# A change to a kernel

A Trainium2 kernel in raw Bass. Each change is traced through the code before it is run; then its result is given, and at the end why.

## The kernel

This version passes the check below. Parts that the changes do not touch are left out, as marked.

~~~python
from contextlib import ExitStack
import concourse.bass as bass
from concourse import mybir
F32 = mybir.dt.float32
F32R = mybir.dt.float32r
I32 = mybir.dt.int32
ALU = mybir.AluOpType
ACT = mybir.ActivationFunctionType
AX_X = mybir.AxisListType.X
BATCH, CHANNELS, IMAGE = 32, 3, 224
GRID = 14
PATCH = IMAGE // GRID
PATCH_DIM = CHANNELS * PATCH * PATCH
PATCHES = GRID * GRID
TXT, DIM = 128, 192
HEADS, HEAD_DIM = 12, 16
EXPERTS, INNER = 3, 384
# ... lines 18 to 24 left out
P = 128
H = 64
KT = PATCH_DIM // P
FIRST = 2
ROW_TILES = -(-(BATCH - FIRST) * PATCHES // P)
OPENING_TILES = 6
DOUBLE_TURNS = 12
TILES = 3
# ... lines 33 to 36 left out
COLS2 = REAL2 + 1
COLS = 2 * P + COLS2
COLS1 = COLS - P
TILE_AT = [0, P, 2 * P]
TILE_COLS = [P, P, COLS2]
QK = 2 * DIM
REST = DIM - P
WIDE = DIM + REST
BLOCKS = DIM // H
PAIRS = HEADS // 2
GROUP = 4
GROUPS = HEADS // GROUP
# ... lines 49 to 53 left out
P_MID = COLS + COLS2
P_COLS = P_MID + COLS1
W_QKV, W_PROJ = 0, 3 * DIM
W_ROWS = 4 * DIM
R_COLS = EXPERTS + EXPERTS % 2
CHUNKS = INNER // P
# ... lines 60 to 68 stand in the diff
VALUE_BANK = [2, 3, 0]
KEEP_BANK = [6, 7, 2, 3, 6, 7]
XT_BANK, YT_BANK, EMBED_BANK, ROUTER_BANK, ROUTE_BANK, PROJ_BANK, DOWN_BANK = 6, 6, 2, 0, 7, 0, 4
# ... lines 72 to 79 left out
        self.sem, self.per_batch = sem, per_batch
    def at(self, batch, count):
        return self.per_batch * batch + count
def later(batch):
    return not (isinstance(batch, int) and batch == 0)
def build(nc, kept_rows, kept_weights, xp, x_first, txt, w_tok, bias, w_a, w_b, w_ffn, w_route, w_down, b_router, rot_cos, rot_sin,
          mask, identity, out):
    with ExitStack() as ctx:
        def sb(name, shape, dt=F32):
            return ctx.enter_context(nc.sbuf_tensor(name, shape, dt))
        def under(name, shape, *others):
            with nc.sbuf_tensor(name, shape, F32) as first:
                pass
            return first, *(sb(other, like, dt) for other, like, dt in others)
        def signal(name, per_batch):
            return Signal(ctx.enter_context(nc.semaphore(name)), per_batch)
        def f32(view):
            return view.bitcast(F32)
# ... lines 98 to 109 left out
        wf = sb("wf", [P, UNITS, BLOCKS, 2, P], F32R)
        wr = sb("wr", [P, BLOCKS, R_COLS], F32R)
        raw_down, w_down_lo = under("raw_down", [P, UNITS, P], ("w_down_lo", [P, UNITS, P], F32R))
        w_down_hi = sb("w_down_hi", [P, UNITS, P], F32R)
# ... lines 114 to 120 stand in the diff
        rstd = sb("rstd", [P, 4, TILES])
        rows = sb("rows", [P, TILES, BLOCKS, 2, H])
        xt = sb("xt", [P, 4, COLS], F32R)
        rms = sb("rms", [P, 4, TILES * 2 * HEADS])
        rotated = sb("rotated", [P, TILES * 2 * HEADS, HEAD_DIM])
        crossed = sb("crossed", [P, TILES * 2 * HEADS, HEAD_DIM // 2])
        v_ones = sb("v_ones", [P, 2, TILES, HEADS // 2, SLOT])
# ... lines 128 to 137 stand in the diff
        h1 = sb("h1", [P, TILES, DIM])
        stats2 = sb("stats2", [P, TILES, 6])
        mean_var2 = sb("mean_var2", [P, TILES, 2])
        rstd2 = sb("rstd2", [P, 4, TILES])
        xt2 = sb("xt2", [P, BLOCKS, 2, COLS], F32R)
        route_e = sb("route_e", [P, TILES * P])
        route = sb("route", [P, 8, TILES, EXPERTS])
        tanh_g = sb("tanh_g", [P, 2, COLS])
# ... lines 146 to 152 stand in the diff
        warm = sb("warm", [P, TILES])
        first_bias = squares[:].rearrange("p a b -> p (a b)")[:, 0:QK].rearrange("p (t d) -> p t d", t=2)
        wide = rows[:].rearrange("p t b a d -> p t (b a d)")[:, :, 0:WIDE]
        ps = ctx.enter_context(nc.psum_tensor("ps", [P, 8, 512], F32))
# ... lines 157 to 162 left out
        s_step = [ctx.enter_context(nc.semaphore(f"patch_step_{j}_loaded")) for j in range(2)]
# ... lines 164 to 170 left out
        s_ffn = [ctx.enter_context(nc.semaphore(f"raw_ffn_{j}_loaded")) for j in range(SPLIT_PARTS)]
# ... lines 172 to 178 left out
        s_down_low = ctx.enter_context(nc.semaphore("down_low"))
# ... lines 180 to 184 left out
        stored = signal("stored", 32)
        o_copied = signal("o_copied", 16)
# ... lines 187 to 193 stand in the diff
        qkv_done = signal("qkv_done", TILES)
        qk_turned = signal("qk_turned", 2 * GROUPS)
        score_done = signal("score_done", 2 * PAIRS)
        value_done = signal("value_done", GROUPS)
# ... lines 198 to 200 left out
        n2_turned = signal("n2_turned", BLOCKS)
        unit_done = signal("unit_done", UNITS)
        down_done = signal("down_done", 2)
# ... lines 204 to 212 left out
        qt_kept = signal("qt_kept", GROUPS)
        exp_done = signal("exp_done", 2 * PAIRS)
        y_kept = signal("y_kept", GROUPS)
        yt_hi = signal("yt_hi", 2)
        n2_applied = signal("n2_applied", TILES)
        xt2_hi = signal("xt2_hi", BLOCKS)
        route_exp = signal("route_exp", 1)
# ... lines 220 to 227 stand in the diff
        n1_moments = signal("n1_moments", 1)
        n1_root = signal("n1_root", 3)
# ... lines 230 to 236 left out
        kt_kept = signal("kt_kept", GROUPS)
# ... lines 238 to 240 left out
        h1_ready = signal("h1_ready", 1)
# ... lines 242 to 244 left out
        xt2_lo = signal("xt2_lo", BLOCKS)
        route_seen = signal("route_seen", 1)
        gate_used = signal("gate_used", UNITS)
        h_ready = signal("h_ready", UNITS)
# ... lines 249 to 255 left out
        def shaped(view, dims, offset=0):
            return bass.AP(view.tensor, view.offset + offset, [list(view.ap[0]), *dims])
        def split_part(t, high):
            q_at, k_at = (0, 2) if high else (2, 0)
            return shaped(qk_split[:], [[2 * DIM + k_at - q_at, 2], [4, DIM // 2], [1, 2]], 2 * t * 2 * DIM + q_at)
        def rotated_part(t):
            return shaped(rotated[:], [[DIM, 2], [2, DIM // 2], [1, 2]], t * QK)
# ... lines 263 to 268 stand in the diff
        raw_a, raw_b = raw[:, 0:W_ROWS], raw[:, W_ROWS:2 * W_ROWS]
        raw_r = raw[:, 2 * W_ROWS:2 * W_ROWS + BLOCKS * R_COLS].rearrange("p (b c) -> p b c", c=R_COLS)
        in_ht = shaped(ht[:], [[BLOCKS * P, SPLIT_AT[3]], [P, BLOCKS], [1, P]])
        raw_f = [in_ht[:, SPLIT_AT[j]:SPLIT_AT[j + 1]] for j in range(3)]
        raw_f += [shaped(spare[:], [[BLOCKS * P, 1], [P, BLOCKS], [1, P]]) for spare in (tanh_g, gated)]
        x1_at = 2 * W_ROWS + BLOCKS * R_COLS
# ... lines 275 to 277 left out
        start_h = (residual, h0)
        raw_rest = shaped(weight_cols[:], [[REST, UNITS], [1, REST]])
# ... lines 280 to 286 stand in the diff
            turn(1, at, 1, True, True, True, True, True)
            with engine.Fori(0, DOUBLE_TURNS) as j:
# ... lines 289 to 293 left out
            for i in range(single + left, BATCH + 1):
                turn(i, ROW_TILES, 0, i < BATCH, i + 2 < BATCH, i + 1 < BATCH, i < BATCH, True)
        @block.sync
        def _(sp):
# ... lines 298 to 321 left out
            sp.dma_start(raw_down[:], w_down[:, 0:UNITS * P].rearrange("p (k c) -> p k c", c=P)).then_inc(s_down, 16)
            sp.dma_start(raw_rest, w_down[:, UNITS * P:UNITS * DIM].rearrange("p (k c) -> p k c", c=REST)).then_inc(s_down, 16)
# ... lines 324 to 327 left out
            def load_hidden(b, stored):
                sp.wait_ge(n1_applied.sem, n1_applied.at(b - 1, 1))
                sp.wait_ge(res_copied.sem, res_copied.at(b - 2, 16))
                sp.wait_ge(rows_stored.sem, rows_stored.at(stored - 1, 16))
# ... lines 332 to 349 left out
                    double_k(m)
            def store_out(b):
# ... lines 352 to 372 stand in the diff
                    sp.wait_ge(hidden_loaded.sem, hidden_loaded.at(b1 - FIRST, 32))
                    sp.wait_ge(txt_loaded.sem, txt_loaded.at(b1 - 1, 32))
# ... lines 375 to 377 left out
                if L:
                    for g in range(GROUPS):
                        double_group(g, b1, g > 0)
                if N:
                    store_rows(at, N)
            def double_all(b):
                for g in range(GROUPS):
# ... lines 385 to 390 left out
            sp.wait_ge(h1_ready.sem, h1_ready.at(0, 1))
# ... lines 392 to 395 left out
            store_rows(2, 2, second_rows)
            double_all(1)
# ... lines 398 to 403 stand in the diff
                return nc.tensor.matmul(dst, lhs, rhs, start=first, stop=last)
            def turned(dst, src, n):
# ... lines 406 to 408 left out
            def split_by_rows(dst, act_t, cols, w0, w1):
                w = slice(w0, w1)
                dst = dst[0:cols.stop - cols.start]
                mm(dst, act_t[:, 0, cols], wa_hi[:, w], True, False)
                mm(dst, act_t[:, 0, cols], wa_lo[:, w], False, False)
                mm(dst, act_t[:, 1, cols], wa_hi[:, w], False, False)
                mm(dst, act_t[:, 2, cols], wb[:, w], False, False)
                return mm(dst, act_t[:, 3, cols], wb[:, w], False, True)
# ... lines 417 to 421 left out
            def embed_first(x, bank):
                for t, n in enumerate((P, SEEN1)):
                    for j in range(KT):
                        last = mm(ps[0:n, bank, t * DIM:(t + 1) * DIM], x[:, j, t * P:t * P + n],
                                  w_tok_s[:, j, :], j == 0, j == KT - 1)
                last.then_inc(s_first_embedded, 1)
            def embed_tile(t, x, bank):
                for j in range(KT):
                    last = mm(ps[:, bank, t * DIM:(t + 1) * DIM], x[:, t, j, :], w_tok_s[:, j, :], j == 0, j == KT - 1)
# ... lines 431 to 435 left out
            def unit(k, b, at, D, A):
                if k == 0:
                    pe.wait_ge(xt2_hi.sem, xt2_hi.at(b, BLOCKS))
                    pe.wait_ge(xt2_lo.sem, xt2_lo.at(b, BLOCKS))
# ... lines 440 to 447 left out
                elif k == 2:
                    if A:
                        pe.wait_ge(qt_kept.sem, qt_kept.at(b + 1, GROUPS))
                    pe.wait_ge(route_seen.sem, route_seen.at(b, 1))
                else:
                    pe.wait_ge(h_ready.sem, h_ready.at(b, k - 2))
# ... lines 454 to 489 left out
            def value(g, b, F):
                if g == 0:
                    pe.wait_ge(v_kept.sem, v_kept.at(b, TILES))
                    if F:
                        pe.wait_ge(h_ready.sem, h_ready.at(b - 1, UNITS - 2))
# ... lines 495 to 505 left out
            def norm1_turn(b, F, bank=XT_BANK):
                pe.wait_ge(n1_applied.sem, n1_applied.at(b, 1))
                if F:
                    pe.wait_ge(h_ready.sem, h_ready.at(b - 2, UNITS))
                for half in range(2):
                    turn_wide(half, wide, bank, n1_turned)
            def y_to_rows(b):
                pe.wait_ge(y_kept.sem, y_kept.at(b, GROUPS))
# ... lines 514 to 527 left out
            def y_to_cols(b, F, bank=YT_BANK):
                pe.wait_ge(y_ready.sem, y_ready.at(b, 1))
                if F:
                    pe.wait_ge(h_ready.sem, h_ready.at(b - 1, UNITS))
# ... lines 532 to 550 left out
            def qk_turn(n, b, at, N):
                if n == 2 and N:
                    pe.wait_ge(rows_added.sem, rows_added.at(at, N))
                elif n == 3:
                    pe.wait_ge(xt2_lo.sem, xt2_lo.at(b - 1, 1))
                elif n == 4:
                    pe.wait_ge(qt_kept.sem, qt_kept.at(b, 1))
                elif n == 5:
                    pe.wait_ge(kt_kept.sem, kt_kept.at(b, 1))
                qk_group(n, KEEP_BANK[n])
            def qk_tile(n, t, bank):
                c, at = TILE_COLS[t], (2 * t + n % 2) * PAIRS + n // 2 * 2
                x = qk_split[0:c, at:at + 2].rearrange("p h d s b -> p (h d s b)")
# ... lines 564 to 575 left out
            def router(b):
                pe.wait_ge(xt2_hi.sem, xt2_hi.at(b, BLOCKS))
                pe.wait_ge(xt2_lo.sem, xt2_lo.at(b, BLOCKS))
                for j in range(BLOCKS):
                    for x in range(2):
                        last = mm(ps[0:R_COLS, ROUTER_BANK, 0:COLS], wr[:, j, :], xt2[:, j, x, :],
                                  j + x == 0, j + x == BLOCKS)
                last.then_inc(router_done.sem, 1)
            def route_turn(b, A):
                pe.wait_ge(route_exp.sem, route_exp.at(b, 1))
                if A:
                    pe.wait_ge(kt_kept.sem, kt_kept.at(b + 1, GROUPS))
                for t in range(TILES):
                    last = mm(ps[:, ROUTE_BANK, t * P:t * P + R_COLS], route_e[0:H, t * P:(t + 1) * P], ident[0:H, 0:R_COLS],
                              True, True)
                last.then_inc(route_turned.sem, 1)
            def weights_turn(b):
# ... lines 593 to 620 stand in the diff
                pe.wait_ge(out_kept.sem, out_kept.at(b, 1))
                for t in range(TILES):
                    for a in range(2):
                        at = (2 * (t % 2) + a) * P
                        last = turned(ps[0:TILE_COLS[t], DOWN_BANK + t // 2, at:at + P], out_cols[:, a, tile_cols(t)], P)
                last.then_inc(out_turned.sem, 1)
            def turn(i, at, N, D, T, L, A, F):
                b0, b1, b2, b3 = i + 2, i + 1, i, i - 1
                for k in range(UNITS):
                    if k == WEIGHTS_UNIT:
                        weights_turn(b3)
                    unit(k, b3, at, D, A)
                    if k == 0:
                        route_turn(b3, A)
                    if A:
                        score(k, b2, F)
                if A:
                    for g in range(GROUPS):
                        value(g, b2, F)
                if L:
                    norm1_turn(b1, F)
                if A:
                    y_to_rows(b2)
                down_main(range(0, 1), b3, A)
                if L:
                    for t in range(TILES):
                        project_qkv(t, b1, A)
                    pe.wait_ge(v_kept.sem, v_kept.at(b1, 1))
                if A:
                    y_to_cols(b2, F)
                down_main(range(1, 5), b3, A)
                if A and L:
                    pe.wait_ge(v_kept.sem, v_kept.at(b1, 2))
                if A:
                    project_y(b2)
                if N:
                    pe.wait_ge(v_kept.sem, v_kept.at(b1, 3))
                    embed(at, N)
                down_main(range(5, 9), b3, A)
                down_rest(range(0, 6), b3, A)
                if A:
                    norm2_turn(b2)
                down_main(range(9, UNITS), b3, A)
# ... lines 664 to 674 stand in the diff
                    pe.wait_ge(qt_kept.sem, qt_kept.at(b, 1))
                elif n == 5:
# ... lines 677 to 698 left out
            for n in range(2, 2 * GROUPS):
# ... lines 700 to 706 left out
            for n in range(2 * PAIRS):
                start_score(n)
                if n == 0:
                    pe.wait_ge(s_step[1], 32)
                    pe.wait_ge(qt_kept.sem, qt_kept.at(0, GROUPS))
# ... lines 712 to 728 left out
            for n in range(4, 2 * GROUPS):
                start_qk_turn(n, 1)
            router(0)
# ... lines 732 to 735 left out
        def _(act):
            def copy(dst, src):
                return nc.scalar.activation(dst, src, ACT.Copy)
# ... lines 739 to 748 left out
            def exp(n, b, bank=0):
                p = 2 * (n // 2)
                act.wait_ge(score_done.sem, score_done.at(b, n + 1))
                if n % 2 == 0:
                    dst, src = probs[:, p:p + 2, 0:P_MID], ps[:, bank:bank + 2, 0:P_MID]
                else:
                    dst, src = probs[:, p:p + 2, P_MID:P_COLS], ps[:, bank:bank + 2, 0:COLS1]
                nc.scalar.activation(dst, src, ACT.Exp, scale=ATTN_SCALE / ROOT_GAIN ** 2).then_inc(exp_done.sem, 1)
            def keep_high(h, dst, bank, turned, b, done):
                act.wait_ge(turned.sem, turned.at(b, h + 1))
                copy(dst, ps[:, bank, 0:COLS]).then_inc(done.sem, 1)
# ... lines 760 to 772 stand in the diff
                    if F:
# ... lines 774 to 779 stand in the diff
                            act.dma_start(x_s[:, t], xp[at + t]).then_inc(x_loaded.sem, 16)
                    if L and k >= 6:
                        t = (k - 6) // 2
                        if k == 6:
                            act.wait_ge(n1_ready.sem, n1_ready.at(b1, 1))
# ... lines 785 to 788 left out
                        if k == UNITS - 1:
                            last.then_inc(n1_applied.sem, 1)
# ... lines 791 to 802 stand in the diff
                        raw_qk = shaped(rotated[:], [[DIM, 2], [1, DIM]], t * QK)
                        copy(raw_qk, qkv_part(t, 0, DIM)).then_inc(qk_kept.sem, 1)
                        if A and t == TILES - 1:
                            for h in range(2):
                                keep_high(h, xt[:, 2 * h, :], YT_BANK + h, yt_turned, b2, yt_hi)
                        nc.scalar.activation(squares_of(t), by_pair(qkv_part(t, 0, DIM)), ACT.Square,
                                             scale=HEAD_DIM ** -0.5).then_inc(squared.sem, 1)
                        copy(v_ones[:, :, t, :, 0:HEAD_DIM],
                             qkv_part(t, DIM, HALF_V).rearrange("p a (h d) -> p a h d", d=HEAD_DIM)).then_inc(v_kept.sem, 1)
# ... lines 812 to 818 stand in the diff
                        twice = shaped(h1[:], [[H, BLOCKS], [0, 2], [1, H]], t * DIM)
                        scaled(rows[:, t], twice, rstd2, t).then_inc(n2_applied.sem, 1)
                if L:
                    for t in range(TILES):
                        act.wait_ge(rot_ready.sem, rot_ready.at(b1, t + 1))
                        copy(split_part(t, True), rotated_part(t)).then_inc(qk_hi.sem, 1)
# ... lines 825 to 832 stand in the diff
                        twice = shaped(ps[:], [[0, 2], [1, COLS]], KEEP_BANK[2 * g] * 512)
                        copy(qt[:, 2 * g:2 * g + 2, :], twice).then_inc(qt_kept.sem, 1)
                        if g == 0:
# ... lines 836 to 841 stand in the diff
                                         bias=router_bias[:, 0:1]).then_inc(route_exp.sem, 1)
            def start_norm1(b):
# ... lines 844 to 849 left out
                copy(wide[:, :, DIM:WIDE], wide[:, :, P:DIM]).then_inc(n1_applied.sem, 1)
            def start_keep_qkv(t, b):
                bank = START_QKV_BANK[b]
                act.wait_ge(qkv_done.sem, qkv_done.at(b, t + 1))
                raw_qk = shaped(rotated[:], [[DIM, 2], [1, DIM]], t * QK)
                copy(raw_qk, qkv_part(t, 0, DIM, bank)).then_inc(qk_kept.sem, 1)
                from_ps = qkv_part(t, DIM, HALF_V, bank).rearrange("p a (h d) -> p a h d", d=HEAD_DIM)
                if b:
                    copy(o[:, t, :].rearrange("p (a h d) -> p a h d", a=2, d=HEAD_DIM), from_ps).then_inc(s_v1, 1)
                else:
                    copy(v_ones[:, :, t, :, 0:HEAD_DIM], from_ps).then_inc(v_kept.sem, 1)
                nc.scalar.activation(squares_of(t), by_pair(qkv_part(t, 0, DIM, bank)), ACT.Square,
                                     scale=HEAD_DIM ** -0.5).then_inc(squared.sem, 1)
            def start_qk_high(b):
                for t in range(TILES):
                    act.wait_ge(rot_ready.sem, rot_ready.at(b, t + 1))
                    copy(split_part(t, True), rotated_part(t)).then_inc(qk_hi.sem, 1)
            def start_keep_q(g, b):
                act.wait_ge(qk_turned.sem, qk_turned.at(b, 2 * g + 1))
                twice = shaped(ps[:], [[0, 2], [1, COLS]], START_KEEP_BANK[b][2 * g] * 512)
                copy(qt[:, 2 * g:2 * g + 2, :], twice).then_inc(qt_kept.sem, 1)
# ... lines 871 to 873 left out
            copy(wa_hi[:], raw_a).then_inc(s_rows_high, 1)
            copy(wb[:], raw_b).then_inc(s_rows_high, 1)
            copy(wr[:], raw_r).then_inc(s_rows_high, 1)
# ... lines 877 to 884 left out
            for j in range(SPLIT_PARTS):
                act.wait_ge(s_ffn[j], 16)
                copy(wf[:, SPLIT_AT[j]:SPLIT_AT[j + 1], :, 0, :], raw_f[j]).then_inc(s_ffn_high, 1)
# ... lines 888 to 909 left out
            for j in range(BLOCKS):
# ... lines 911 to 914 left out
            nc.scalar.activation(w_down_hi[:], raw_down[:], ACT.Copy, scale=0.5).then_inc(s_down_high, 1)
# ... lines 916 to 918 left out
            nc.scalar.activation(route_e[0:R_COLS, 0:COLS], ps[0:R_COLS, ROUTER_BANK, 0:COLS], ACT.Exp, scale=-1.0,
# ... lines 920 to 922 left out
        def _(pool):
            def mask_last(p, b):
                pool.wait_ge(exp_done.sem, exp_done.at(b, 2 * p + 1))
                d = probs[0:REAL2, 2 * p:2 * p + 2, P_LAST:P_MID]
                nc.gpsimd.tensor_tensor(d, d, shaped(causal[0:REAL2], [[0, 2], [1, COLS2]]), ALU.mult).then_inc(masked.sem, 1)
            def mask_full(p, b):
                pool.wait_ge(exp_done.sem, exp_done.at(b, 2 * p + 2))
                d = shaped(probs[:], [[P_COLS, 2], [P_MID, 2], [1, P]], 2 * p * P_COLS)
                nc.gpsimd.tensor_tensor(d, d, shaped(causal[:], [[0, 2], [0, 2], [1, P]]), ALU.mult).then_inc(masked.sem, 1)
            def inverse_root(b, moments, mv, coef, root, ready):
# ... lines 933 to 937 left out
                nc.gpsimd.tensor_tensor(coef[:, 2, :], mv[:, :, 0], coef[:, 0, :], ALU.mult).then_inc(root.sem, 1)
                pool.wait_ge(root.sem, root.at(b, 3))
# ... lines 940 to 965 stand in the diff
                nc.gpsimd.memset(power[:, n, :], value).then_inc(s_power, 1)
            pool.wait_ge(s_power, 3)
# ... lines 968 to 975 left out
        def _(dve):
# ... lines 977 to 981 left out
            def up(k, b):
                dve.wait_ge(gate_used.sem, gate_used.at(b, k + 1))
                v.tensor_tensor(ht[:, k, :], gated[:, k % 2, :], ps[:, UP[k % 3], 0:COLS], ALU.mult).then_inc(h_ready.sem, 1)
            def sum_out(b):
                dve.wait_ge(out_turned.sem, out_turned.at(b, 1))
                dve.wait_ge(o_copied.sem, o_copied.at(b, 16))
                held = [(o[:, 0:2], shaped(ps[:], [[2 * P, 2], [1, 2 * P]], DOWN_BANK * 512)),
                        (o[0:COLS2, 2:3], ps[0:COLS2, DOWN_BANK + 1:DOWN_BANK + 2, 0:2 * P])]
                for rows_o, rows_ps in held:
                    v.tensor_tensor(rows_o, rows_o, rows_ps[:, :, 0:DIM], ALU.add).then_inc(out_chain.sem, 1)
                for n, (rows_o, rows_ps) in enumerate(held):
                    dve.wait_ge(out_chain.sem, out_chain.at(b, n + 1))
# ... lines 994 to 1002 stand in the diff
                    v.tensor_tensor(h[0:n, t, :], ps[0:n, bank, t * DIM:(t + 1) * DIM],
                                    first_bias[0:n, t, :], ALU.add).then_inc(h0_ready.sem, 1)
# ... lines 1005 to 1017 left out
            def keep_low(h, dst, hi, bank, high, b, low):
                dve.wait_ge(high.sem, high.at(b, h + 1))
                v.tensor_tensor(dst, ps[:, bank, 0:COLS], f32(hi), ALU.subtract).then_inc(low.sem, 1)
            half = HEAD_DIM // 2
            def norm2_low(j, b):
                keep_low(j, xt2[:, j, 1, :], xt2[:, j, 0, :], N2_BANK[j], xt2_hi, b, xt2_lo)
            def rotate(t, b):
                rot = shaped(rotated[:], [[2 * HEAD_DIM, HEADS], [HEAD_DIM, 2], [1, half]], t * QK)
                cross = shaped(crossed[:], [[HEAD_DIM, HEADS], [half, 2], [1, half]], t * DIM)
                s = shaped(sin_t[:], [[0, HEADS], [half, 2], [1, half]], t * HEAD_DIM)
                c = shaped(cos_t[:], [[0, HEADS], [0, 2], [1, half]], t * half)
# ... lines 1029 to 1067 left out
            def low_part(t, b):
                dve.wait_ge(qk_hi.sem, qk_hi.at(b, t + 1))
                v.tensor_tensor(split_part(t, False), rotated_part(t), f32(split_part(t, True)),
                                ALU.subtract).then_inc(qk_lo.sem, 1)
# ... lines 1072 to 1075 left out
            def divide_rows(b):
# ... lines 1077 to 1079 left out
                v.reciprocal(row_sum[0:COLS2, 2, :], yr[0:COLS2, 2, :, HEAD_DIM]).then_inc(row_chain.sem, 1)
# ... lines 1081 to 1087 left out
            def add_residual(b):
# ... lines 1089 to 1095 left out
                v.tensor_tensor(h1[:, 2], ps[:, PROJ_BANK + 1, 0:DIM], residual[:, 2], ALU.add).then_inc(h1_ready.sem, 1)
# ... lines 1097 to 1100 left out
            def route_pick(n, b):
                s = [route[:, 2, :, e] for e in range(EXPERTS)]
                keep = [route[:, 3, :, e] for e in range(EXPERTS)]
                m = [route[:, 4, :, e] for e in range(EXPERTS)]
# ... lines 1105 to 1124 left out
                elif n == 6:
                    total = shaped(route[:, 4, :, 1:2], [[EXPERTS, TILES], [0, EXPERTS]])
                    by_expert = shaped(route[:, 6], [[1, TILES], [TILES, EXPERTS]])
                    last = v.tensor_tensor(by_expert, route[:, 5], total, ALU.mult)
                last.then_inc(pick_chain.sem, 1)
            def hold_weights(b):
# ... lines 1131 to 1137 stand in the diff
                    sum_out(b3 - 1)
                for k in range(UNITS):
                    gate(k, b3)
                    if k == WEIGHTS_UNIT:
                        hold_weights(b3)
                    up(k, b3)
                    if k == 0:
                        route_sum(b3)
                        for n in range(3):
                            route_pick(n, b3)
# ... lines 1148 to 1164 stand in the diff
                    rms_sum(0, b1)
                    rotate(2, b1)
                if A:
                    for h in range(2):
                        keep_low(h, xt[:, 2 * h + 1, :], xt[:, 2 * h, :], YT_BANK + h, yt_hi, b2, yt_lo)
                if L:
                    rms_sum(1, b1)
# ... lines 1172 to 1177 stand in the diff
                    moments(h1, stats2, stats2_chain, b2, rstd2, mean_var2, n2_moments)
# ... lines 1179 to 1184 stand in the diff
                if L:
                    rotate_add(b1)
                    for t in range(TILES):
# ... lines 1188 to 1197 stand in the diff
                    for j in range(BLOCKS):
                        norm2_low(j, b2)
            def split_ffn(j):
                u = slice(SPLIT_AT[j], SPLIT_AT[j + 1])
                dve.wait_ge(s_ffn_high, j + 1)
                v.tensor_tensor(wf[:, u, :, 1, :], raw_f[j], f32(wf[:, u, :, 0, :]), ALU.subtract).then_inc(s_ffn_split, 1)
# ... lines 1204 to 1220 left out
            v.memset(route_e[:], 0.0)
# ... lines 1222 to 1227 left out
            v.tensor_tensor(wa_lo[:], raw_a, f32(wa_hi[:]), ALU.subtract).then_inc(s_rows_split, 1)
            v.tensor_tensor(wb[H:P], raw_b[H:P], f32(wb[H:P]), ALU.subtract).then_inc(s_rows_split, 1)
            v.tensor_tensor(wr[H:P], raw_r[H:P], f32(wr[H:P]), ALU.subtract).then_inc(s_rows_split, 1)
# ... lines 1231 to 1261 left out
            dve.wait_ge(h1_ready.sem, h1_ready.at(0, 1))
# ... lines 1263 to 1273 left out
            for n, (raw_w, low, high) in enumerate(((raw_down[:], w_down_lo[:], w_down_hi[:]),
                                                    (raw_rest, w_down_rest[:, :, 1, :], w_down_rest[:, :, 0, :]))):
                dve.wait_ge(s_down_high, n + 1)
                v.scalar_tensor_tensor(out=low, in0=raw_w, scalar=0.5, in1=f32(high), op0=ALU.mult,
                                       op1=ALU.subtract).then_inc(s_down_low, 1)
            turns(dve, turn)
            sum_out(BATCH - 1)
def kernel(x, txt, L0_tok_W_lin, L0_tok_b_lin, L0_tok_cls_token, L0_attn_qkv_w, L0_attn_c_proj_w,
# ... lines 1282 to 1338 left out
    kept_weights = nc.dram_tensor("kept_weights", (EXPERTS, TILES * P), F32, kind="Internal").ap()
# ... lines 1340 to 1342 left out
~~~

## The check

Each version is built for the chip and then run in the instruction-level simulator with its race detector on. The run must end, and the outputs must be finite and agree with the reference within bounds. A version can fail by a data race, a semaphore race, a deadlock, NaN or inf, wrong values, a read of memory that it has not written, or a refusal by the build. The simulator fills memory that was never written with NaN and refuses most reads of bytes that still belong to an earlier tile.

## Change 1, to the kernel above

~~~diff
--- before.py
+++ after.py
@@ -60,9 +60,9 @@
 UNITS = FFNS * CHUNKS
 SUMS = 2
 ROUTED = UNITS - CHUNKS
-HIGH_AT = GROUP * (2 * COLS - P + COLS2)
-EARLY_HIGH = 7
-WEIGHTS_UNIT = 5
+EARLY_LOW, MIDDLE_LOW = 5, 9
+LATE_AT = GROUP * (2 * COLS - P + COLS2)
+WEIGHTS_UNIT = 4
 SPLIT_AT = [0, 4, 8, 10, 11, 12]
 QKV_BANK = [6, 0, 2]
 N2_BANK = [3, 0, 1]
@@ -114,7 +114,7 @@
         w_down_rest = sb("w_down_rest", [P, UNITS, 2, REST], F32R)
         x_s = sb("x_s", [P, 2, KT, P])
         embed_rows = sb("embed_rows", [P, 2, DIM])
-        second_rows = sb("second_rows", [P, 2, DIM])
+        second_rows, h_early = under("second_rows", [P, 2, DIM], ("h_early", [P, EARLY_LOW, COLS], F32R))
         h0 = sb("h0", [P, TILES, DIM])
         stats = sb("stats", [P, TILES, 6])
         mean_var = sb("mean_var", [P, TILES, 2])
@@ -128,10 +128,10 @@
         residual = sb("residual", [P, TILES, DIM])
         qt = sb("qt", [P, PAIRS, COLS], F32R)
         kt = sb("kt", [P, PAIRS, COLS], F32R)
-        probs, qk_split, _, h_high, _ = under(
+        probs, qk_split, _, h_late, _ = under(
             "probs", [P, HEADS, P_COLS], ("qk_split", [P, TILES * 2 * PAIRS, HEAD_DIM, 2, 2], F32R),
-            ("before_high", [P, HIGH_AT - TILES * 2 * QK], F32), ("h_high", [P, UNITS, COLS], F32R),
-            ("behind_high", [P, HEADS * P_COLS - HIGH_AT - UNITS * COLS], F32))
+            ("before_late", [P, LATE_AT - TILES * 2 * QK], F32), ("h_late", [P, UNITS - EARLY_LOW, COLS], F32R),
+            ("behind_late", [P, HEADS * P_COLS - LATE_AT - (UNITS - EARLY_LOW) * COLS], F32))
         y_cols = sb("y_cols", [P, GROUPS, COLS])
         y_wide = sb("y_wide", [P, TILES, WIDE])
         row_sum = sb("row_sum", [P, TILES, HEADS])
@@ -146,7 +146,7 @@
         gated = sb("gated", [P, 2, COLS])
         ht, h_low = under("ht", [P, UNITS, COLS], ("h_low", [P, UNITS, COLS], F32R))
         weight_cols = sb("weight_cols", [P, EXPERTS, COLS])
-        weight_held = sb("weight_held", [EXPERTS * TILES, P])
+        weight_held = route_e[H:H + EXPERTS * TILES, 0:P]
         out_cols = sb("out_cols", [P, 2, COLS])
         o = sb("o", [P, TILES, DIM])
         squares = sb("squares", [P, 2 * TILES * PAIRS, SQUARE])
@@ -187,7 +187,7 @@
         weights_turned = signal("weights_turned", 1)
         weights_held = signal("weights_held", 1)
         weights_stored = signal("weights_stored", 16)
-        weights_loaded = signal("weights_loaded", 16)
+        weights_loaded = [signal(f"weights_{e}_loaded", 16) for e in range(EXPERTS)]
         qk_doubled = [signal(f"qk_doubled_{m}", 48) for m in range(PAIRS)]
         embedded = signal("embedded", 1)
         n1_turned = signal("n1_turned", 2)
@@ -220,8 +220,7 @@
         h_rounded = signal("h_rounded", UNITS)
         out_kept = signal("out_kept", 1)
         h_weighted = signal("h_weighted", ROUTED)
-        shared_low = signal("shared_low", CHUNKS)
-        routed_low = signal("routed_low", ROUTED)
+        h_lowered = signal("h_lowered", UNITS)
         tanh_done = signal("tanh_done", UNITS)
         h0_ready = signal("h0_ready", 2)
         rows_added = signal("rows_added", 1)
@@ -263,6 +262,8 @@
         def squares_of(t):
             return shaped(squares[:], [[PAIRS * SQUARE, 2], [SQUARE, PAIRS], [1, 2 * HEAD_DIM]], t * HEADS * SQUARE)
         weights_at = ps[0:EXPERTS * TILES, UP[WEIGHTS_UNIT % 3], COLS:COLS + P]
+        def high_part(k):
+            return h_early[:, k, :] if k < EARLY_LOW else h_late[:, k - EARLY_LOW, :]
         def qkv_part(t, at, width, bank=QKV_BANK):
             return ps[:, bank[t]:bank[t] + 2, at:at + width]
         raw = probs[:].rearrange("p a b -> p (a b)")
@@ -280,7 +281,7 @@
         block = ctx.enter_context(nc.Block())
         tile_rows = kept_rows.rearrange("(s p) d -> s p d", p=P)
         weight_rows = kept_weights.rearrange("e (t p) -> (e t) p", p=P)
-        weight_spread = bass.AP(kept_weights.tensor, kept_weights.offset, [[0, P], [TILES * P, EXPERTS], [1, COLS]])
+        weight_spread = [bass.AP(kept_weights.tensor, kept_weights.offset + e * TILES * P, [[0, P], [1, COLS]]) for e in range(EXPERTS)]
         batch_rows = kept_rows[0:(BATCH - FIRST) * PATCHES].rearrange("(b n) d -> b n d", n=PATCHES)
         def turns(engine, turn):
             at, double, single = OPENING_TILES, 2, 2 + DOUBLE_TURNS
@@ -352,21 +353,25 @@
                 sp.wait_ge(summed.sem, summed.at(b, SUMS))
                 sp.dma_start(out[b, 0:2 * P, :].rearrange("(t p) d -> p t d", p=P), o[:, 0:2, :]).then_inc(stored.sem, 16)
                 sp.dma_start(out[b, 2 * P:TOKENS, :], o[0:REAL2, 2, :]).then_inc(stored.sem, 16)
-                sp.wait_ge(stored.sem, stored.at(b, 32))
+            def store_weights(b):
+                sp.wait_ge(weights_held.sem, weights_held.at(b, 1))
+                sp.dma_start(weight_rows, weight_held).then_inc(weights_stored.sem, 16)
             def spread_weights(b):
-                sp.wait_ge(weights_held.sem, weights_held.at(b, 1))
-                sp.dma_start(weight_rows, weight_held[:]).then_inc(weights_stored.sem, 16)
                 if later(b):
                     sp.wait_ge(h_weighted.sem, h_weighted.at(b - 1, ROUTED))
                 sp.wait_ge(weights_stored.sem, weights_stored.at(b, 16))
-                sp.dma_start(weight_cols[:], weight_spread).then_inc(weights_loaded.sem, 16)
+                for e in range(EXPERTS):
+                    sp.dma_start(weight_cols[:, e, :], weight_spread[e]).then_inc(weights_loaded[e].sem, 16)
             def turn(i, at, N, D, T, L, A, F):
                 b0, b1, b2, b3 = i + 2, i + 1, i, i - 1
-                sp.wait_ge(h1_ready.sem, h1_ready.at(b3, 1))
                 if later(b3):
                     store_out(b3 - 1)
+                store_weights(b3)
+                spread_weights(b3)
+                if later(b3):
+                    sp.wait_ge(stored.sem, stored.at(b3 - 1, 32))
+                sp.wait_ge(h1_ready.sem, h1_ready.at(b3, 1))
                 sp.dma_start(o[:], h1[:]).then_inc(o_copied.sem, 16)
-                spread_weights(b3)
                 if L:
                     if A:
                         sp.wait_ge(h1_ready.sem, h1_ready.at(b2, 1))
@@ -398,6 +403,7 @@
             store_rows(4, 2)
             turns(sp, turn)
             store_out(BATCH - 1)
+            sp.wait_ge(stored.sem, stored.at(BATCH - 1, 32))
         @block.tensor
         def _(pe):
             def mm(dst, lhs, rhs, first, last):
@@ -593,28 +599,25 @@
                 pe.wait_ge(pick_chain.sem, pick_chain.at(b, 7))
                 pe.wait_ge(h_ready.sem, h_ready.at(b, WEIGHTS_UNIT - 2))
                 turned(weights_at, route[:, 6].rearrange("p t e -> p (t e)"), P).then_inc(weights_turned.sem, 1)
-            def wait_low(k, b, A):
-                if k < CHUNKS:
-                    pe.wait_ge(shared_low.sem, shared_low.at(b, k + 1))
-                else:
-                    pe.wait_ge(routed_low.sem, routed_low.at(b, k - CHUNKS + 1))
+            def wait_low(k, b):
+                pe.wait_ge(h_lowered.sem, h_lowered.at(b, k + 1))
             def down_main(units, b, A):
                 for k in units:
                     if k == 0 and not later(b):
                         pe.wait_ge(s_down_low, 2)
-                    wait_low(k, b, A)
+                    wait_low(k, b)
                     acc = ps[:, DOWN_BANK, 0:COLS]
                     mm(acc, w_down_hi[:, k, :], h_low[:, k, :], k == 0, False)
-                    mm(acc, w_down_lo[:, k, :], h_high[:, k, :], False, False)
-                    last = mm(acc, w_down_hi[:, k, :], h_high[:, k, :], False, k == UNITS - 1)
+                    mm(acc, w_down_lo[:, k, :], high_part(k), False, False)
+                    last = mm(acc, w_down_hi[:, k, :], high_part(k), False, k == UNITS - 1)
                     if k == UNITS - 1:
                         last.then_inc(down_done.sem, 1)
             def down_rest(units, b, A):
                 for k in units:
-                    wait_low(k, b, A)
+                    wait_low(k, b)
                     w = w_down_rest[:, k].rearrange("p s c -> p (s c)")
                     mm(ps[:, DOWN_BANK + 1, 0:COLS], w, h_low[:, k, :], k == 0, False)
-                    last = mm(ps[:, DOWN_BANK + 1, 0:COLS], w, h_high[:, k, :], False, k == UNITS - 1)
+                    last = mm(ps[:, DOWN_BANK + 1, 0:COLS], w, high_part(k), False, k == UNITS - 1)
                     if k == UNITS - 1:
                         last.then_inc(down_done.sem, 1)
             def out_turn(b):
@@ -664,11 +667,14 @@
                 down_rest(range(6, UNITS), b3, A)
                 if L:
                     first_groups(b1)
-                    for n in range(2, 2 * GROUPS):
+                    for n in range(2, 4):
+                        qk_turn(n, b1, at, N)
+                if A:
+                    router(b2)
+                if L:
+                    for n in range(4, 2 * GROUPS):
                         qk_turn(n, b1, at, N)
                 out_turn(b3)
-                if A:
-                    router(b2)
             def start_qk_turn(n, b):
                 bank = START_KEEP_BANK[b][n]
                 if n == 4:
@@ -760,13 +766,16 @@
             def keep_y(g, b):
                 act.wait_ge(value_done.sem, value_done.at(b, g + 1))
                 copy(y_cols[:, g, :], ps[:, VALUE_BANK[g], 0:COLS]).then_inc(y_kept.sem, 1)
+            def keep_out(b):
+                act.wait_ge(down_done.sem, down_done.at(b, 2))
+                copy(out_cols[:], ps[:, DOWN_BANK:DOWN_BANK + 2, 0:COLS]).then_inc(out_kept.sem, 1)
             def round_h(units, b):
                 for k in units:
                     if k < CHUNKS:
                         act.wait_ge(h_ready.sem, h_ready.at(b, k + 1))
                     else:
                         act.wait_ge(h_weighted.sem, h_weighted.at(b, k - CHUNKS + 1))
-                    copy(h_high[:, k, :], ht[:, k, :]).then_inc(h_rounded.sem, 1)
+                    copy(high_part(k), ht[:, k, :]).then_inc(h_rounded.sem, 1)
             def turn(i, at, N, D, T, L, A, F):
                 b0, b1, b2, b3 = i + 2, i + 1, i, i - 1
                 for k in range(UNITS):
@@ -774,6 +783,8 @@
                         tanh(k, b3)
                     if A:
                         exp(k, b2)
+                    if CHUNKS <= k < 2 * CHUNKS:
+                        round_h(range(k - CHUNKS, k - CHUNKS + 1), b3)
                     if N and k == 7:
                         act.wait_ge(embedded.sem, embedded.at(at, 0))
                         for t in range(N):
@@ -791,12 +802,13 @@
                 if A:
                     keep_y(0, b2)
                     keep_y(1, b2)
-                    round_h(range(0, CHUNKS), b3)
+                round_h(range(CHUNKS, EARLY_LOW), b3)
+                if A:
                     keep_y(2, b2)
                 if L:
                     for h in range(2):
                         keep_high(h, xt[:, 2 * h, :], XT_BANK + h, n1_turned, b1, xt_hi)
-                round_h(range(CHUNKS if A else 0, EARLY_HIGH), b3)
+                round_h(range(EARLY_LOW, MIDDLE_LOW), b3)
                 if L:
                     for t in range(TILES):
                         act.wait_ge(qkv_done.sem, qkv_done.at(b1, t + 1))
@@ -812,7 +824,7 @@
                 if A and not L:
                     for h in range(2):
                         keep_high(h, xt[:, 2 * h, :], YT_BANK + h, yt_turned, b2, yt_hi)
-                round_h(range(EARLY_HIGH, UNITS), b3)
+                round_h(range(MIDDLE_LOW, UNITS), b3)
                 if A:
                     act.wait_ge(n2_ready.sem, n2_ready.at(b2, 1))
                     for t in range(TILES):
@@ -825,8 +837,8 @@
                 if A:
                     for j in range(BLOCKS):
                         keep_high(j, xt2[:, j, 0, :], N2_BANK[j], n2_turned, b2, xt2_hi)
-                act.wait_ge(down_done.sem, down_done.at(b3, 2))
-                copy(out_cols[:], ps[:, DOWN_BANK:DOWN_BANK + 2, 0:COLS]).then_inc(out_kept.sem, 1)
+                if not L:
+                    keep_out(b3)
                 if L:
                     for g in range(GROUPS):
                         act.wait_ge(qk_turned.sem, qk_turned.at(b1, 2 * g + 1))
@@ -836,6 +848,7 @@
                             act.wait_ge(qt_kept.sem, qt_kept.at(b1, 1))
                             for m in range(2):
                                 act.dma_start(f32(qt[1 - m:P:2, m, :]), f32(qt[m:P:2, m, :])).then_inc(qk_doubled[m].sem, 16)
+                            keep_out(b3)
                 if A:
                     act.wait_ge(router_done.sem, router_done.at(b2, 1))
                     nc.scalar.activation(route_e[0:R_COLS, 0:COLS], ps[0:R_COLS, ROUTER_BANK, 0:COLS], ACT.Exp, scale=-1.0,
@@ -940,26 +953,25 @@
                 nc.gpsimd.tensor_tensor(coef[:, 3, :], coef[:, 2, :], power[:, 2, :], ALU.mult).then_inc(ready.sem, 1)
             def weigh(units, b):
                 for k in units:
-                    if k == CHUNKS:
-                        pool.wait_ge(weights_loaded.sem, weights_loaded.at(b, 16))
+                    if k % CHUNKS == 0:
+                        loaded = weights_loaded[k // CHUNKS - 1]
+                        pool.wait_ge(loaded.sem, loaded.at(b, 16))
                     pool.wait_ge(h_ready.sem, h_ready.at(b, k + 1))
                     nc.gpsimd.tensor_tensor(ht[:, k, :], ht[:, k, :], weight_cols[:, k // CHUNKS - 1, :],
                                             ALU.mult).then_inc(h_weighted.sem, 1)
-            def low_h(k, b):
-                pool.wait_ge(h_rounded.sem, h_rounded.at(b, k + 1))
-                nc.gpsimd.tensor_tensor(h_low[:, k, :], ht[:, k, :], f32(h_high[:, k, :]), ALU.subtract).then_inc(routed_low.sem, 1)
             def turn(i, at, N, D, T, L, A, F):
+                early = iter(range(CHUNKS, UNITS))
                 for p in range(PAIRS):
                     if A:
                         mask_last(p, i)
+                        if p > 3:
+                            weigh([next(early)], i - 1)
                         mask_full(p, i)
+                        if p > 2:
+                            weigh([next(early)], i - 1)
                     if L and p == 2:
                         inverse_root(i + 1, n1_moments, mean_var, rstd, n1_root, n1_ready)
-                for units in (range(CHUNKS, EARLY_HIGH), range(EARLY_HIGH, UNITS)):
-                    weigh(units, i - 1)
-                    if A:
-                        for k in units:
-                            low_h(k, i - 1)
+                weigh(early, i - 1)
                 if A:
                     inverse_root(i, n2_moments, mean_var2, rstd2, n2_root, n2_ready)
             for n, value in enumerate((LN_EPS, -0.5, -1.0)):
@@ -994,9 +1006,8 @@
                     v.tensor_tensor(rows_o[:, :, P:DIM], rows_o[:, :, P:DIM], rows_ps[:, :, DIM:2 * P],
                                     ALU.add).then_inc(summed.sem, 1)
             def low_h(k, b):
-                low = shared_low if k < CHUNKS else routed_low
                 dve.wait_ge(h_rounded.sem, h_rounded.at(b, k + 1))
-                v.tensor_tensor(h_low[:, k, :], ht[:, k, :], f32(h_high[:, k, :]), ALU.subtract).then_inc(low.sem, 1)
+                v.tensor_tensor(h_low[:, k, :], ht[:, k, :], f32(high_part(k)), ALU.subtract).then_inc(h_lowered.sem, 1)
             def first_sum(b, h, bank):
                 dve.wait_ge(s_first_embedded, b + 1)
                 for t, n in enumerate((P, SEEN1)):
@@ -1131,7 +1142,7 @@
                 dve.wait_ge(weights_turned.sem, weights_turned.at(b, 1))
                 if later(b):
                     dve.wait_ge(weights_stored.sem, weights_stored.at(b - 1, 16))
-                v.tensor_copy(weight_held[:], weights_at).then_inc(weights_held.sem, 1)
+                v.tensor_copy(weight_held, weights_at).then_inc(weights_held.sem, 1)
             def turn(i, at, N, D, T, L, A, F):
                 b0, b1, b2, b3 = i + 2, i + 1, i, i - 1
                 if later(b3):
@@ -1148,17 +1159,21 @@
                     if k == 1:
                         for n in range(3, 7):
                             route_pick(n, b3)
+                    if 5 <= k < 8:
+                        low_h(k - 5, b3)
                     if k == 2 and L:
                         dve.wait_ge(txt_loaded.sem, txt_loaded.at(b1 - 1, 32))
                         dve.wait_ge(hidden_loaded.sem, hidden_loaded.at(b1 - FIRST, 32))
                         moments(h0, stats, stats_chain, b1, rstd, mean_var, n1_moments)
-                for k in range(CHUNKS if A else UNITS):
+                for k in range(CHUNKS, EARLY_LOW):
                     low_h(k, b3)
                 if L:
                     for h in range(2):
                         keep_low(h, xt[:, 2 * h + 1, :], xt[:, 2 * h, :], XT_BANK + h, xt_hi, b1, xt_lo)
                 if A:
                     divide_rows(b2)
+                for k in range(EARLY_LOW, MIDDLE_LOW - 1):
+                    low_h(k, b3)
                 if L:
                     rotate(0, b1)
                     rotate(1, b1)
@@ -1172,6 +1187,7 @@
                     rms_sum(2, b1)
                     for n in range(2):
                         rms_step(n, b1)
+                low_h(MIDDLE_LOW - 1, b3)
                 if A:
                     add_residual(b2)
                     dve.wait_ge(h1_ready.sem, h1_ready.at(b2, 1))
@@ -1179,6 +1195,8 @@
                 if L:
                     for n in range(2, RSQRT_STEPS):
                         rms_step(n, b1)
+                for k in range(MIDDLE_LOW, UNITS):
+                    low_h(k, b3)
                 if N:
                     dve.wait_ge(rows_stored.sem, rows_stored.at(at, 0))
                     embed_sum(at, N)
@@ -1188,10 +1206,9 @@
                         rms_scale(t, b1)
                     for t in range(TILES):
                         low_part(t, b1)
-                    norm2_low(0, b2)
+                    for j in range(BLOCKS):
+                        norm2_low(j, b2)
                     keep_k(0, b1, KEEP_BANK)
-                    norm2_low(1, b2)
-                    norm2_low(2, b2)
                     keep_k(1, b1, KEEP_BANK)
                     keep_k(2, b1, KEEP_BANK)
                 elif A:
~~~

### Trace

1. Hunks in order.
- Constants: `EARLY_LOW, MIDDLE_LOW = 5, 9`; `WEIGHTS_UNIT` 5 to 4, so `weights_at` moves from bank `UP[2]` to `UP[1]`.
- `h_early` (5 units) takes the bytes of `second_rows`; `h_late` (7 units) lies inside `probs`.
- `weight_held` becomes `route_e[64:73, 0:128]`.
- `weights_loaded` becomes three semaphores; `h_lowered` replaces `shared_low` and `routed_low`.
- `high_part(k)` selects the buffer; `weight_spread` becomes three patterns.
- SP: weights are stored and spread before the `h1` copy; the wait on `stored` moves after them.
- PE: `wait_low` uses `h_lowered`; `router` moves before `qk_turn(4)`.
- ACT: `round_h(0..2)` moves into the unit loop at k = 3..5; `keep_out` moves.
- Pool: `weigh` is interleaved with the masks; its `low_h` is gone.
- DVE: `low_h(0..2)` moves into the unit loop at k = 5..7, the rest is spread out; `norm2_low` goes before `keep_k`.

2. Sizes. `REAL2` is not printed. 196 patches, 128 text tokens and a class token would give 325 tokens, so REAL2 = 69, COLS2 = 70, COLS = 326, P_COLS = 594. `LATE_AT` = 4·594 = 2376 and `qk_split` takes 2304, so `before_late` is 72. `h_late` is 7·326 = 2282 and ends at 4658, below 8·594 = 4752. `behind_late` is 7128 − 2376 − 2282 = 2470, positive. SBUF grows by about 6520 − 1536 − 512 = 4472 bytes per partition; the full total cannot be formed from the printed lines.

3. Does `h_late` overwrite live `probs`? It covers heads 4 to 7, read by `value(1)`. The first late write is `round_h(range(EARLY_LOW, MIDDLE_LOW), b3)`, which follows `keep_y(2, b2)` and its wait on `value_done`. Closed by that wait.

4. `weight_held` on partitions 64..72: `route_turn` reads `route_e[0:H]` and the exponential writes `route_e[0:R_COLS]`, so the bytes are disjoint. The copy from PSUM partition 0 to SBUF partition 64 has a single PSUM input, legal for DVE. Reuse is held by `weights_stored.at(b - 1, 16)`.

5. Spread: each pattern is `[[0, P], [1, COLS]]` at offset e·384, matching `weight_cols[:, e, :]`. `weigh` waits at k = 3, 6, 9 on entries 0, 1, 2. With A the Pool takes 3 at p = 3, 4 and 5 at p = 4, 6 and 7 at p = 5, then 8..11; without A it takes all nine at the end. Every unit is taken once.

6. Can the moved SP work deadlock? `store_weights(b3)` needs DVE at k = 4, which needs `weights_turn` and `pick_chain` 7, finished at k = 1. Nothing there needs the later `h1` copy. `weights_turn` waits for `h_ready` 2, so `up(1)` has left `UP[1]`; unit 7 waits for `h_ready` 5, after `hold_weights`. No cycle.

7. Rounding counts: ACT goes 0..2, 3..4, 5..8, 9..11; DVE lowers 0..2, 3..4, 5..7, 8, 9..11. Both are in order, so `h_lowered.at(b, k + 1)` names the right unit. `h_low` overlays `ht`; each `low_h(k)` waits for `h_rounded`, and routed rounding waits for `h_weighted`.

8. `second_rows` under `h_early`: the store of tiles 2 and 3 must have read the rows before `round_h(0)` of turn 1. Its completion wait would lie in the omitted opening; undecided, no verdict rests on it.

9. What did the removed ordering carry? Formerly DVE ran `low_h(0)` only after the whole unit loop, so PE's wait on `shared_low` 1 in `down_main` also implied that all twelve `gate` and `up` had ended. Now `if 5 <= k < 8: low_h(k - 5, b3)` increments `h_lowered` right after `up(5)`. Which PSUM bank does `down_main(0)` write? `acc = ps[:, DOWN_BANK, 0:COLS]`, bank 4.

10. Do the unit slots contain bank 4? Unit k uses slot k % 3, and waits for `h_ready(b, k - 2)`, so there are three slots. `score` and `exp` hold banks 0 and 1 all through the loop. The `GATE` and `UP` lists are omitted, but the waits locate them: unit 2 waits for `qt_kept` (banks 6, 2, 6) and `route_seen` (bank 7), so slot 2 is 6 and 7. `value(0)` waits for `h_ready` 10, that is `up(9)`, which fits slot 0 at banks 2 and 3. Slot 1 is thus banks 4 and 5, used by units 1, 4, 7, 10.

11. Middle turns, L and A set: `norm1_turn` comes before `down_main(0)` and, with F, waits `h_ready.at(b - 2, UNITS)`, where b1 − 2 = b3. All twelve `up` are finished; bank 4 is free there.

12. Turn i = 31, L false: `norm1_turn` is skipped. `value` waits for `h_ready` 10, and `y_to_rows` for `y_kept` 3. ACT reaches `keep_y(2)` after `tanh(11)` and `round_h(3..4)`; no printed line waits for `up(10)`, which is `h_ready` 11. Bank 4 may be open.

13. Turn i = 32, A and L false: PE runs the twelve units, `weights_turn`, `route_turn`, then goes straight to `down_main(range(0, 1), b3, A)`. Unit 11 waits for `h_ready` 9, so `up(8)` is finished. `down_main(0)` then waits only for `h_lowered.at(31, 1)`, given after `up(5)`. Its first matmul has `start` and overwrites bank 4 columns 0..325.

14. Who still uses bank 4? `gate(10)`/`tanh(10)` or `up(10)` read unit 10's result in slot 1. `up(10)` must follow `gate(9)`, `up(9)`, `tanh(10)` and `gate(10)`, none of which PE awaits. No semaphore orders that read against the write. The Trainium skill's PSUM page says that two engines in one bank and quadrant at once collide and that the hardware does not arbitrate, so a semaphore has to guard it. Did the old kernel hold here? Yes: without A, `low_h` for all units came after the loop. The edge is really lost.

15. Remaining PE and ACT moves: `router` in bank 0 waits for `xt2_hi` and `xt2_lo` at 3, so the bank 0 readers of `n2_turned` are finished. `keep_out` waits for `down_done` 2, issued on PE before `first_groups`. `qk_turn(4)` and `(5)` wait on `qt_kept` and `kt_kept` 1, both given without needing `out_turn`. These close.

16. Weighing: the forecast is a data race in PSUM bank 4. `down_main(0)` overwrites unit 10's half-consumed result, certainly unordered in the last turn and possibly also at i = 31. The race report should come before any value comparison; wrong values would be its consequence. The inference of slot 1 is a link not printed directly.

Verdict before the run: it fails with a data race (chance of passing: 10 in 100).

### Result

The version failed with a data race.

~~~text
PsumBankConflict: PSUM bank conflict (core 0): PE WRITE(ps) and the earlier DVE READ(ps) both use PSUM bank 4, partitions 0-31, and nothing orders them: the earlier instruction is DVE instruction #3456 and engine PE is only synchronized with DVE instructions through #3455.
Prior Instruction I-8259 : DVE TensorScalarPtr wait:S[tanh_done]>=371 out=[dt.float32@gated_set:[[652, 128], [1, 326]]] in=[dt.float32@tanh_g_set:[[652, 128], [1, 326]], 1, dt.float32@ps_set+2048:[[4096, 128], [1, 326]]] op0=AluOpType.add reverse0=False op1=AluOpType.mult reverse1=False apply_transpose=False is_tensor_scalar_addr=False is_scalar_tensor_tensor=True is_tensor_tensor_scan=False negate_second_output=False  update:S[gate_used]++1
Current Instruction I-4307 :  PE Matmult wait:S[h_lowered]>=361 out=[dt.float32@ps_set+2048:[[4096, 128], [1, 326]]] in=[dt.float32r@h_low_set:[[3912, 128], [1, 326]], dt.float32r@w_down_hi_set:[[1536, 128], [1, 128]]] start_tensor_calc=True stop_tensor_calc=False tile_size=(128, 128) tile_position=(0, 0) 
~~~

## Trying a fix

Steps 9 to 14 found it. `h_lowered` 361 = 12·30 + 1 is `down_main(0)` of turn 31, step 12's case; `tanh_done` 371 = 12·30 + 11 is `gate(10)`, still reading bank 4 (element 2048). PE must await `up(10)`; `down_main` covers turn 32 too.

~~~diff
--- before.py
+++ after.py
@@ -604,4 +604,6 @@
             def down_main(units, b, A):
                 for k in units:
+                    if k == 0:
+                        pe.wait_ge(h_ready.sem, h_ready.at(b, UNITS - 1))
                     if k == 0 and not later(b):
                         pe.wait_ge(s_down_low, 2)
~~~

`h_ready` 11 follows `up(10)`, which follows `gate(10)` and `tanh(10)`, so bank 4 is drained before `down_main(0)`. `down_rest` starts after `h_lowered` 9, given past the whole loop. PE has already issued all twelve units, and nothing up to `up(10)` needs `down_main`, so no cycle arises. Middle turns already have this edge. The remaining risk is a second fault in the rest of turn 31 or in turn 32, where unprinted lines take part. Chance of passing: 87 in 100.

The patched version passed the check.

The run confirms the patch, though not on a chip: nothing further fails in turns 31 and 32, the forecast's remaining risk. It cures the fault by adding the missing order from `gate(10)`, by way of the later `up(10)`, to the first write of bank 4. It gives up only the start of `down_main` before `up(10)` in turns that skip `norm1_turn`; the early rounding and lowering stay. The try's "PE must await `up(10)`" asks more than the reported fault needs: the reader in the message is `gate(10)`, so a wait for `gate_used` 11 of that batch would also order it, and `tanh(10)` comes before it by the wait on `tanh_done`.

## Why change 1 failed

The deciding rule is that two engines in one PSUM bank and quadrant need a semaphore between them; it stands in the message and on the Trainium skill's PSUM page. Before the change, `for k in range(CHUNKS if A else UNITS):` ran `low_h(0)` after the whole unit loop, so `wait_low(0)` also protected bank 4.

On a chip. By that page a chip raises a collision error and may return wrong data when the accesses overlap; not run.

The trace in hindsight. The forecast was right, by the real cause. Steps 9 to 14 decided it: the early `h_lowered`, bank 4 in slot 1, and the turns without `norm1_turn`.

Step 10 inferred slot 1 from waits because the `GATE` and `UP` lists are left out; the message confirms bank 4 for `gate(10)`, while bank 5 stays unconfirmed. Step 12's doubt about i = 31 is settled: batch 30 is the reported one. The i = 32 case in steps 13 and 14 is not what the failing run reported, but follows from the printed waits. Step 2's COLS = 326 is confirmed by the message. Step 8's doubt rested on left-out lines; the patched version passes without touching them.

To carry over. When a producer's signal is moved earlier inside a loop, list what else its waiter relied on it to order, above all the last readers of a PSUM bank the waiter overwrites, and test the closing turns where the other waits are switched off.
